# A change to a kernel

A Trainium2 kernel in Tile for eight cores. Each change is traced through the code before it is run; then its result is given, and at the end why.

## The inputs

From the reference program:

~~~python
kernel_name = 'mk_sandwich_d1_jaxref_r4_d23767'
_drawn_inputs = setup_float32
def setup_float32(seed: int=0):
    np.random.seed(seed)
    _w = jnp.asarray
    def _L0_attn_setup():
        import jax, jax.numpy as jnp
        import numpy as np
        def log_g(x):
            return jnp.where(x >= 0, jnp.log(jax.nn.relu(x) + 0.5), -jax.nn.softplus(-x))
        key = jax.random.key(0)
        k1, k2, k3 = jax.random.split(key, 3)
        B, S, D = (4, 1024, 512)
        D_INNER = int(D * 1.5)
        x = jax.random.normal(k1, (B, S, D), dtype=jnp.float32)
        w_hg = jax.random.normal(k2, (D, 2 * D_INNER), dtype=jnp.float32) * D ** (-0.5)
        w_out = jax.random.normal(k3, (D_INNER, D), dtype=jnp.float32) * D_INNER ** (-0.5)
        return {'x': x, 'w_hg': w_hg, 'w_out': w_out}
    _L0_attn_in = _L0_attn_setup()
    def _L0_ffn_setup():
        import jax, jax.numpy as jnp
        import numpy as np
        NUM_EXPERTS = 8
        TOP_K = 2
        EMB = 512
        MLP = 1024
        B, S = (4, 256)
        key = jax.random.key(0)
        ks = jax.random.split(key, 5)
        scale_x = 1.0
        return {'x': jax.random.normal(ks[0], (B, S, EMB), dtype=jnp.float32), 'gate_kernel': jax.random.normal(ks[1], (EMB, NUM_EXPERTS), dtype=jnp.float32) / np.sqrt(EMB), 'w0_kernel': jax.random.normal(ks[2], (NUM_EXPERTS, EMB, MLP), dtype=jnp.float32) / np.sqrt(EMB), 'w1_kernel': jax.random.normal(ks[3], (NUM_EXPERTS, EMB, MLP), dtype=jnp.float32) / np.sqrt(EMB), 'wo_kernel': jax.random.normal(ks[4], (NUM_EXPERTS, MLP, EMB), dtype=jnp.float32) / np.sqrt(MLP)}
    _L0_ffn_in = _L0_ffn_setup()
    _d = {'L0_attn_x': _L0_attn_in['x'], 'L0_attn_w_hg': _L0_attn_in['w_hg'], 'L0_attn_w_out': _L0_attn_in['w_out'], 'L0_ffn_gate_kernel': _L0_ffn_in['gate_kernel'], 'L0_ffn_w0_kernel': _L0_ffn_in['w0_kernel'], 'L0_ffn_w1_kernel': _L0_ffn_in['w1_kernel'], 'L0_ffn_wo_kernel': _L0_ffn_in['wo_kernel']}
    _x0 = _d['L0_attn_x']
    _d['L0_attn_x'] = jax.random.normal(jax.random.fold_in(jax.random.key(0), 1), (2, 1024, 512), dtype=_x0.dtype)
    del _x0
    return _d
def setup_float32(seed=0):
    import zlib
    import numpy as np
    out = dict(_drawn_inputs(seed))
    spreads = {}
    factors = {}
    for name, (base, spread) in spreads.items():
        noise = np.random.default_rng([zlib.crc32(name.encode()), seed]).standard_normal(out[name].shape)
        drawn = base * np.exp(spread * noise) if base else spread * noise
        out[name] = jnp.asarray(drawn.astype(out[name].dtype))
    for name, factor in factors.items():
        out[name] = (out[name] * factor).astype(out[name].dtype)
    return out
def setup_inputs():
    return {k: jnp.asarray(v).astype(jnp.bfloat16) for k, v in setup_float32(0).items()}
~~~

## The kernel

This version passes the check below.

~~~python
import numpy as np
from concourse import dve_ops, mybir
import concourse.bass as bass
from concourse.libnrt import PhysicalAddress, get_dma_mask_from_physical, logical_to_physical_core_id
BF = mybir.dt.bfloat16
F16 = mybir.dt.float16
F32 = mybir.dt.float32
I32 = mybir.dt.int32
U32 = mybir.dt.uint32
ALU = mybir.AluOpType
ACT = mybir.ActivationFunctionType
ET = mybir.EngineType
RG = [list(range(8))]
EPS = 1e-5
DEPTH = 4
NE = 4
W = 512
BIG = 3.38e38
LOADS = (9, 20)
YW = 768
def input_shard_spec():
    return {
        "L0_attn_x": ("core_a", ("core_b", "hbm"), None),
        "L0_ffn_w0_kernel": ("hbm", None, None),
        "L0_ffn_w1_kernel": ("hbm", None, None),
        "L0_ffn_wo_kernel": ("hbm", None, None),
    }
def kernel(tc, ins, outs):
    nc = tc.nc
    pe = nc.tensor
    x_in = ins["L0_attn_x"]
    whg_in = ins["L0_attn_w_hg"]
    wout_in = ins["L0_attn_w_out"]
    g_in = ins["L0_ffn_gate_kernel"]
    w0_in, w1_in, wo_in = ins["L0_ffn_w0_kernel"], ins["L0_ffn_w1_kernel"], ins["L0_ffn_wo_kernel"]
    out = outs[0]
    ctab = np.zeros((8, 20), np.float32)
    for c in range(8):
        for s in range(8):
            m = 1.0 if (s // 4 == c // 4 and s % 4 < c % 4) else 0.0
            ctab[c, s] = m
            ctab[c, 8 + s] = 1.0 - m
        ctab[c, 16:20] = NE * (c % 2) + np.arange(NE)
    ctab_t = nc.inline_tensor(ctab, name="ctab")
    sb_cm = tc.sbuf_pool(name="sb", bufs=1)
    sb = sb_cm.__enter__()
    at_cm = tc.sbuf_pool(name="at", bufs=1)
    ps_cm = tc.psum_pool(name="ps", bufs=1)
    ps = ps_cm.__enter__()
    at = at_cm.__enter__()
    chain = []
    def load(dst, src):
        d = nc.sync.dma_start(out=dst, in_=src)
        if len(chain) >= DEPTH:
            tc.add_manual_dep(d.ins, chain[-DEPTH].ins.name, mybir.DependencyInfo(mybir.DependencyClass.Sync, mybir.DependencyReason.DATA), reason="pace")
        chain.append(d)
    x_sb = sb.tile([128, 2, 512], BF, name="x_sb")
    nc.sync.dma_start(out=x_sb[:, 0], in_=x_in[0, 0:128])
    nc.scalar.dma_start(out=x_sb[:, 1], in_=x_in[0, 128:256])
    whg = at.tile([128, 4, 1536], BF, name="whg")
    whg_v = whg_in.rearrange("(k p) e -> p k e", p=128)
    for lo in (0, 384):
        nc.sync.dma_start(out=whg[:, :, lo:lo + 384], in_=whg_v[:, :, lo:lo + 384])
        nc.sync.dma_start(out=whg[:, :, 768 + lo:1152 + lo], in_=whg_v[:, :, 768 + lo:1152 + lo])
    wout = at.tile([128, 6, 512], BF, name="wout")
    nc.sync.dma_start(out=wout[:], in_=wout_in.rearrange("(k p) d -> p k d", p=128))
    gk = sb.tile([128, 4, 8], BF, name="gk")
    nc.sync.dma_start(out=gk[:], in_=g_in.rearrange("(k p) e -> p k e", p=128))
    pid = nc.sync.partition_id()
    cm = sb.tile([128, 20], F32, name="cm")
    nc.sync.dma_start(out=cm[:], in_=ctab_t[bass.ds(pid, 1), :].to_broadcast([128, 20]))
    wts, walls, pieces = [], [], []
    for e in range(NE):
        wall = sb.tile([128, 24, 512], BF, name=f"wall_{e}")
        walls.append(wall)
        w0 = wall[:, 0:8].rearrange("p (k a) m -> p k (a m)", a=2)
        w1 = wall[:, 8:16].rearrange("p (k a) m -> p k (a m)", a=2)
        wo = wall[:, 16:24]
        for dst, srcw in ((w0, w0_in[e]), (w1, w1_in[e]), (wo, wo_in[e])):
            n = dst.shape[1]
            sv = srcw.rearrange("(k p) m -> p k m", p=128)
            for q in range(4):
                pieces.append((dst[:, q * n // 4:(q + 1) * n // 4], sv[:, q * n // 4:(q + 1) * n // 4]))
        wts.append((w0, w1, wo))
    def load_weights(lo, hi, after=None):
        for i in range(lo, hi):
            load(*pieces[i])
            if after is not None:
                tc.add_manual_dep(chain[-1].ins, after.ins.name, mybir.DependencyInfo(mybir.DependencyClass.Sync, mybir.DependencyReason.DATA), reason="pace")
    load_weights(0, LOADS[0])
    hb = [ps.tile([128, 512], F32, name=f"hb{i}") for i in range(4)]
    yb = [ps.tile([128, 512], F32, name=f"yb{i}") for i in range(2)]
    G = ps.tile([128, 512], F32, name="G")
    CP = ps.tile([128, 512], F32, name="CP")
    H0 = CP[:].bitcast(F16)[:, 0:512].rearrange("p (a b) -> p a b", a=4)
    H = [H0, yb[1][:].bitcast(F16)[:, 0:512].rearrange("p (a b) -> p a b", a=4)]
    zb = sb.tile([128, 512], BF, name="zb")
    nc.vector.memset(zb[:], 0.0)
    def warm(n, rhs):
        for _ in range(n):
            pe.matmul(hb[3][:, 0:rhs.shape[1]], zb[:, 0:128], rhs, start=True, stop=True, skip_group_check=True)
    for z in (G, CP):
        pe.matmul(z[:], zb[:, 0:128], zb[:], start=True, stop=True, skip_group_check=True)
    warm(7, zb[:])
    tiny = sb.tile([128, 1], F32, name="tiny")
    nc.vector.memset(tiny[:], 0.0)
    epst = sb.tile([128, 1], F32, name="epst")
    nc.vector.memset(epst[:], EPS)
    nc.scalar.activation(tiny[:], tiny[:], ACT.Sqrt)
    ebase = sb.tile([128, 4], F32, name="ebase")
    nc.vector.memset(ebase[:], float(np.e))
    cx = sb.tile([128, 2, 5], F32, name="cx")
    c0 = sb.tile([128, 2, 5], F32, name="c0")
    nc.vector.memset(c0[:], 1.0)
    nc.vector.memset(c0[:, :, 0:1], 0.0)
    nc.vector.memset(cx[:], 0.0)
    mone = sb.tile([128, 4], F32, name="mone")
    nc.vector.memset(mone[:], -1.0)
    zeros = sb.tile([128, 256], F32, name="zeros")
    nc.vector.memset(zeros[:], 0.0)
    onesf = sb.tile([128, 9], F32, name="onesf")
    nc.vector.memset(onesf[:], 1.0)
    ones16 = sb.tile([128, 128], F16, name="ones16")
    nc.gpsimd.memset(ones16[:], 1.0)
    id16 = sb.tile([128, 128], F16, name="id16")
    nc.gpsimd.affine_select(out=id16[:], in_=ones16[:], pattern=[[-1, 128]], compare_op=ALU.is_equal, fill=0.0, base=0, channel_multiplier=1)
    ones = sb.tile([128, 128], BF, name="ones")
    nc.gpsimd.memset(ones[:], 1.0)
    tri = sb.tile([128, 128], BF, name="tri")
    nc.gpsimd.affine_select(out=tri[:], in_=ones[:], pattern=[[1, 128]], compare_op=ALU.is_gt, fill=0.0, base=0, channel_multiplier=-1)
    idb = sb.tile([128, 128], BF, name="idb")
    nc.gpsimd.affine_select(out=idb[:], in_=ones[:], pattern=[[-1, 128]], compare_op=ALU.is_equal, fill=0.0, base=0, channel_multiplier=1)
    def std(mv, nm):
        sd = sb.tile([128, 1], F32, name=f"sd_{nm}")
        nc.scalar.activation(sd[:], mv[:, 1:2], ACT.Sqrt, bias=epst[:])
        return sd
    def recip(sd, nm):
        rs = sb.tile([128, 1], F32, name=f"rs_{nm}")
        nc.vector.reciprocal(rs[:], sd[:])
        return rs
    def table(func, after):
        return nc.scalar.activation(tiny[:], after, func, scale=0.0, bias=epst[:])
    x1s = sb.tile([128, 2, 512], F32, name="x1s")
    x2n = sb.tile([128, 2, 512], F16, name="x2n")
    xpe = sb.tile([128, 2, 512], F16, name="xpe")
    ypo = sb.tile([128, 2, 512], BF, name="ypo")
    ype = sb.tile([128, 2, 512], BF, name="ype")
    xo = sb.tile([128, 2, 512], BF, name="xo")
    every = walls[0][:, 0:16].rearrange("p (r t) d -> p r t d", t=2)
    recv = sb.tile([48, 256], F16, name="recv")
    lgm = sb.tile([128, 2, 8], F32, name="lgm")
    lgo = sb.tile([128, 2, 8], F32, name="lgo")
    shift = sb.tile([128, 2], F32, name="shift")
    posm = sb.tile([128, 4, NE], F32, name="posm")
    w12 = sb.tile([128, 4, 2], F32, name="w12")
    slot = sb.tile([128, 4, 2], F32, name="slot")
    cnt_i = sb.tile([1, 16], I32, name="cnt_i")
    off_i = sb.tile([1, 16], I32, name="off_i")
    yp = [[sb.tile([128, 2, YW], BF, name=f"yp{h}{i}") for i in range(2)] for h in range(2)]
    mkz = sb.tile([128, 8, NE], BF, name="mkz")
    nc.vector.memset(mkz[:], 0.0)
    sA = sb.tile([128, 6, 9], F32, name="sA")
    sH = sb.tile([128, 6, 9], F32, name="sH")
    nc.vector.memset(sA[:], 0.0)
    nc.vector.memset(sH[:], 0.0)
    def to_pair(cc, dst, srcap, sem):
        for arm in tc.SwitchCoreId([ET.Pool], n=128):
            pa = PhysicalAddress.from_phys(arm.pa.phys ^ 1)
            cc.remote_dma(dst, srcap, remote_sem=sem, pid=pa.pnc, routing_id=pa.rid, dma_engine_mask=0xFFFF)
        cc.wait_inc(sem, 16, acquire=[dst])
    cc_cm = tc.collective(replica_groups=RG, shared_outs=[recv[:], xpe[:], lgo[:]], sems=3)
    cc = cc_cm.__enter__()
    xnT = at.tile([128, 4, 256], F16, name="xnT")
    mvs, sds = [], []
    for t in range(2):
        st = sb.tile([128, 6], F32, name=f"st_x{t}")
        mv = sb.tile([128, 2], F32, name=f"mv_x{t}")
        nc.vector.bn_stats(st[:], x_sb[:, t])
        nc.vector.bn_aggr(mv[:], st[:])
        mvs.append(mv)
        sds.append(std(mv, f"x{t}"))
    table(ACT.Sigmoid, sds[1][:])
    for t in range(2):
        mv, rs = mvs[t], recip(sds[t], f"x{t}")
        xn = sb.tile([128, 512], F16, name=f"xn{t}")
        nc.vector.tensor_scalar(out=xn[:], in0=x_sb[:, t], scalar1=mv[:, 0:1], scalar2=rs[:], op0=ALU.subtract, op1=ALU.mult)
        for k in range(4):
            pe.transpose(H[t][:, k], xn[:, k * 128:(k + 1) * 128], id16[:])
        (nc.scalar.copy if t == 0 else nc.vector.tensor_copy)(xnT[:, :, t * 128:(t + 1) * 128], H[t])
    hl = at.tile([128, 6, 256], F16, name="hl")
    Ac = at.tile([128, 6, 256], F16, name="Ac")
    with tc.sbuf_pool(name="sc", bufs=3) as sc:
        A_, S_, V_ = {}, {}, {}
        def scanA(j):
            nc.vector.tensor_tensor_scan(out=Ac[:, j], data0=A_[j][:], data1=zeros[:], initial=1.0, op0=ALU.mult, op1=ALU.add)
        def scanH(j):
            nc.vector.tensor_tensor_scan(out=hl[:, j], data0=A_[j][:], data1=V_[j][:], initial=0.0, op0=ALU.mult, op1=ALU.add)
        def gv(j):
            hg, sg, g = S_[j]
            if j in VEC:
                nc.vector.scalar_tensor_tensor(out=g[:], in0=hg[:, 0], scalar=0.5, in1=sg[:, 0], op0=ALU.add, op1=ALU.max)
            v = sc.tile([128, 256], F32, name="v")
            nc.gpsimd.tensor_tensor(out=v[:], in0=g[:], in1=sg[:, 1], op=ALU.mult)
            V_[j] = v
        VEC = (0, 4, 5)
        order = {0: ["A0", "g0"], 1: ["A1", "h0"], 2: ["A2", "h1"], 3: ["A3", "h2"], 4: ["g4", "A4"], 5: ["g5", "h3", "A5", "h4", "h5"]}
        with tc.manual_schedule(engines={ET.DVE}):
            for j in range(6):
                hg = hb[j % 4][:].rearrange("p (s c) -> p s c", s=2)
                for s in range(2):
                    for k in range(4):
                        pe.matmul(hg[:, s], whg[:, k, s * 768 + j * 128:s * 768 + (j + 1) * 128], xnT[:, k], start=(k == 0), stop=(k == 3), skip_group_check=True)
                a = sc.tile([128, 256], F32, name="a", bufs=6)
                nc.scalar.activation(a[:], hg[:, 1], ACT.Sigmoid, scale=-1.0)
                A_[j] = a
                sg = sc.tile([128, 2, 256], F32, name="sg")
                g = sc.tile([128, 256], F32, name="g")
                S_[j] = (hg, sg, g)
                if j not in VEC:
                    rl = sc.tile([128, 256], F32, name="rl")
                    ng = sc.tile([128, 256], F32, name="ng")
                    nc.scalar.activation(ng[:], hg[:, 0], ACT.Relu, scale=-1.0)
                    nc.scalar.activation(rl[:], hg[:, 0], ACT.Relu)
                    nc.scalar.activation(sg[:, 1], hg[:, 1], ACT.Sigmoid)
                    nc.scalar.activation(sg[:, 0], ng[:], ACT.Sigmoid, scale=-1.0)
                    nc.gpsimd.tensor_tensor(out=g[:], in0=rl[:], in1=sg[:, 0], op=ALU.add)
                    gv(j)
                else:
                    last_a = nc.scalar.activation(sg[:], hg, ACT.Sigmoid)
                for op in order[j]:
                    {"A": scanA, "h": scanH, "g": gv}[op[0]](int(op[1]))
    pe.transpose(H0[0:6, 0], Ac[:, :, 255], id16[:])
    pe.transpose(H0[0:6, 1], hl[:, :, 255], id16[:])
    endsT = sb.tile([6, 256], F16, name="endsT")
    ecp = nc.vector.tensor_copy(endsT[:], H0[0:6, 0:2].rearrange("p a b -> p (a b)"))
    warm(12, hl[:, 5])
    inc = cc.remote_dma_broadcast_einops(recv[:], endsT[:], remote_sem=cc.sems[0], repeat="R p f -> S (R p) f")
    cc.wait_inc(cc.sems[0], inc, acquire=[recv[:]])
    def later(ins_):
        tc.add_manual_dep(ins_.ins, ecp.ins.name, mybir.DependencyInfo(mybir.DependencyClass.Sync, mybir.DependencyReason.DATA), reason="idle time")
    iota1 = sb.tile([128, 512], F16, name="iota1")
    later(nc.gpsimd.iota(iota1[:], pattern=[[1, 512]], base=1, channel_multiplier=0, allow_small_or_imprecise_dtypes=True))
    sp = table(ACT.Sqrt, sds[1][:])
    tc.add_manual_dep(sp.ins, last_a.ins.name, mybir.DependencyInfo(mybir.DependencyClass.Sync, mybir.DependencyReason.DATA), reason="table")
    for q in range(4):
        yz = nc.scalar.copy(yp[q // 2][q % 2][:].rearrange("p d s -> p (d s)").rearrange("p (a b) -> p a b", b=512), zb[:].unsqueeze(1).to_broadcast([128, 3, 512]))
        tc.add_manual_dep(yz.ins, last_a.ins.name, mybir.DependencyInfo(mybir.DependencyClass.Sync, mybir.DependencyReason.DATA), reason="idle time")
    for t in range(2):
        for j in range(6):
            pe.matmul(yb[t][:], hl[:, j, t * 128:(t + 1) * 128], wout[:, j], start=(j == 0), stop=False, skip_group_check=True)
    for i in range(2):
        pe.transpose(H0[:, i, 0:48], recv[:, i * 128:(i + 1) * 128], id16[0:48, 0:48])
    for _ in range(4):
        pe.matmul(hb[3][:], recv[:, 0:128], zb[0:48, :], start=True, stop=True, skip_group_check=True)
    rv = [H0[:, i, 0:48].rearrange("p (r i) -> p i r", r=8) for i in range(2)]
    cm_m = cm[:, 0:8].unsqueeze(1).to_broadcast([128, 6, 8])
    cm_n = cm[:, 8:16].unsqueeze(1).to_broadcast([128, 6, 8])
    nc.vector.tensor_tensor(out=sA[:, :, 1:9], in0=rv[0], in1=cm_n, op=ALU.max)
    nc.vector.tensor_tensor(out=sH[:, :, 1:9], in0=rv[1], in1=cm_m, op=ALU.mult)
    hin = sb.tile([128, 6, 9], F32, name="hin")
    hs = nc.vector.tensor_tensor_scan(out=hin[:].rearrange("p a b -> p (a b)"), data0=sA[:].rearrange("p a b -> p (a b)"), data1=sH[:].rearrange("p a b -> p (a b)"), initial=0.0, op0=ALU.mult, op1=ALU.add)
    load_weights(LOADS[0], LOADS[1], hs)
    Ah = at.tile([128, 6, 256], F16, name="Ah")
    for j in range(6):
        if True:
            nc.vector.tensor_scalar(out=Ah[:, j], in0=Ac[:, j], scalar1=hin[:, j, 8:9], scalar2=None, op0=ALU.mult)
    for t in range(2):
        for j in range(6):
            pe.matmul(yb[t][:], Ah[:, j, t * 128:(t + 1) * 128], wout[:, j], start=False, stop=(j == 5), skip_group_check=True)
    warm(14, Ah[:, 5])
    x2T = at.tile([128, 2, 4, 128], F16, name="x2T")
    TB = [z[:].bitcast(F16)[:, 0:256].rearrange("p (a b) -> p a b", a=2) for z in (CP, G, hb[0], hb[1])]
    def tpose(t, h):
        for k in range(2):
            pe.transpose(TB[2 * t + h][:, k], x2n[:, t, (2 * h + k) * 128:(2 * h + k + 1) * 128], id16[:])
        (nc.scalar.copy if h == 0 else nc.vector.tensor_copy)(x2T[:, t, 2 * h:2 * h + 2], TB[2 * t + h])
    def logits(t):
        lp = (hb[2], yb[0])[t][:, 0:8]
        for k in range(4):
            pe.matmul(lp, x2T[:, t, k], gk[:, k], start=(k == 0), stop=(k == 3), skip_group_check=True)
        nc.scalar.copy(lgm[:, t], lp)
    def bn(t, srcap, nm):
        st = sb.tile([128, 6], F32, name=f"st_{nm}{t}")
        nc.vector.bn_stats(st[:], srcap)
        return st
    def ag(t, st, nm):
        mv = sb.tile([128, 2], F32, name=f"mv_{nm}{t}")
        nc.vector.bn_aggr(mv[:], st[:])
        return mv, std(mv, f"{nm}{t}")
    def resid(t, rs):
        nc.vector.scalar_tensor_tensor(out=x1s[:, t], in0=yb[t][:], scalar=rs[:], in1=x_sb[:, t], op0=ALU.mult, op1=ALU.add)
    def norm(t, mv2, rs2):
        nc.vector.tensor_scalar(out=x2n[:, t], in0=x1s[:, t], scalar1=mv2[:, 0:1], scalar2=rs2[:], op0=ALU.subtract, op1=ALU.mult)
    with tc.manual_schedule(engines={ET.DVE}):
        mo0, so0 = ag(0, bn(0, yb[0][:], "o"), "o")
        ro0 = recip(so0, "o0")
        resid(0, ro0)
        mo1, so1 = ag(1, bn(1, yb[1][:], "o"), "o")
        by0 = bn(0, x1s[:, 0], "y")
        ro1 = recip(so1, "o1")
        my0, sy0 = ag(0, by0, "y")
        resid(1, ro1)
        ry0 = recip(sy0, "y0")
        by1 = bn(1, x1s[:, 1], "y")
        norm(0, my0, ry0)
        my1, sy1 = ag(1, by1, "y")
        ry1 = recip(sy1, "y1")
        norm(1, my1, ry1)
        h0, h1 = (mo0, ro0), (mo1, ro1)
    table(ACT.Silu, ry1[:])
    to_pair(cc, xpe[:], x2n[:], cc.sems[1])
    for t, hh in ((0, h0), (1, h1)):
        nc.gpsimd.tensor_tensor(out=shift[:, t:t + 1], in0=hh[0][:, 0:1], in1=hh[1][:], op=ALU.mult)
    with tc.manual_schedule(engines={ET.PE}):
        for t in range(2):
            for h in range(2):
                tpose(t, h)
        for t in range(2):
            logits(t)
    to_pair(cc, lgo[:], lgm[:], cc.sems[2])
    mx = sb.tile([128, 4, 8], F32, name="mx")
    ix = sb.tile([128, 4, 8], U32, name="ix")
    for t in range(4):
        lg = (lgm if t < 2 else lgo)[:, t % 2]
        mxi = nc.vector.max(mx[:, t], lg)
        nc.vector.max_index(ix[:, t], mx[:, t], lg)
    load_weights(LOADS[1], 12 * NE, mxi)
    dd = sb.tile([128, 4], F32, name="dd")
    nc.gpsimd.tensor_tensor(out=dd[:], in0=mx[:, :, 1], in1=mx[:, :, 0], op=ALU.subtract)
    nc.gpsimd.tensor_tensor(out=dd[:], in0=ebase[:], in1=dd[:], op=ALU.pow)
    den = sb.tile([128, 4], F32, name="den")
    nc.gpsimd.tensor_scalar(out=den[:], in0=dd[:], scalar1=1.0, scalar2=None, op0=ALU.add)
    nc.gpsimd.tensor_tensor(out=w12[:, :, 0], in0=den[:], in1=mone[:], op=ALU.pow)
    nc.gpsimd.tensor_tensor(out=w12[:, :, 1], in0=dd[:], in1=w12[:, :, 0], op=ALU.mult)
    mjj = sb.tile([128, 4, 2, NE], BF, name="mjj")
    nc.vector.tensor_tensor(out=mjj[:], in0=cm[:, 16:20].unsqueeze(1).unsqueeze(1).to_broadcast([128, 4, 2, NE]), in1=ix[:, :, 0:2].unsqueeze(3).to_broadcast([128, 4, 2, NE]), op=ALU.is_equal)
    mk = mkz[:, 4:8]
    nc.vector.tensor_tensor(out=mk, in0=mjj[:, :, 0], in1=mjj[:, :, 1], op=ALU.add)
    rp = G[:, 32:56].rearrange("p (t e) -> p t e", t=6)
    for s_ in range(1, 5):
        pe.matmul(rp[:, 0:5], ones[:], mkz[:, 4 - s_:9 - s_], start=(s_ == 1), stop=False, skip_group_check=True)
    pe.matmul(rp[:, 0:4], tri[:], mk, start=False, stop=True, skip_group_check=True)
    for i in range(2):
        pe.matmul(rp[:, 5], ones[:], mk[:, i], start=(i == 0), stop=(i == 1), skip_group_check=True)
    for _ in range(1):
        pe.matmul(hb[3][0:32, :], mkz[:].rearrange("p a b -> p (a b)"), zb[:], start=True, stop=True, skip_group_check=True)
    nc.vector.scalar_tensor_tensor(out=posm[:], in0=rp[:, 0:4], scalar=1.0, in1=mk, op0=ALU.add, op1=ALU.mult)
    nc.vector.tensor_scalar(out=cnt_i[:, 0:4], in0=rp[0:1, 4], scalar1=1.0, scalar2=None, op0=ALU.max)
    rsb = sb.tile([128, 6, NE], F32, name="rsb")
    nc.vector.tensor_copy(rsb[:], rp)
    xt = [x2n[:, 0], x2n[:, 1], xpe[:, 0], xpe[:, 1]]
    cc_cm.__exit__(None, None, None)
    at_cm.__exit__(None, None, None)
    ff_cm = tc.sbuf_pool(name="ff", bufs=2)
    ff = ff_cm.__enter__()
    srs = {}
    def shapes(eng, first, cols, n, top, nm):
        regs = [eng.alloc_register(f"{nm}{i}") for i in range(n)]
        eng.load(regs, cnt_i[0:1, cols:cols + n])
        rs_ = [eng.shape_register(first + i) for i in range(n)]
        cs = [eng.snap(r, donate=True, min_val=1, max_val=top) for r in regs]
        for i in range(0, n, 4):
            eng.move_shape(rs_[i:i + 4], [[(1, c), (1, 1), (1, 1), (1, 1)] for c in cs[i:i + 4]])
        for i, sr in enumerate(rs_):
            srs[eng, first + i] = sr
    def dyn(eng, i, ap):
        return ap.shape_from_register(srs[eng, i])
    shapes(pe, 0, 0, 1, W, "cntp")
    shapes(nc.scalar, 0, 0, 4, W, "cnta")
    aux = [yb[0], yb[1], G, CP]
    axn = [0]
    lb = hb
    lbn = [0]
    def onehot(e, t, P):
        o, i = P[t][:], iota1[:]
        if e > 0:
            o, i = dyn(nc.vector, e, o), dyn(nc.vector, e, i)
        nc.vector.tensor_scalar(out=o, in0=i, scalar1=posm[:, t, e:e + 1], scalar2=None, op0=ALU.is_equal)
    def onehots():
        return [ff.tile([128, W], BF, name=f"P{t}") for t in range(4)]
    def bank():
        axn[0] += 1
        return aux[axn[0] % 4]
    def gather(e, P, d, xg):
        z = bank()
        for t in range(4):
            pe.matmul(dyn(pe, e, z[:]), xt[t][:, d * 128:(d + 1) * 128], dyn(pe, e, P[t][:]), start=(t == 0), stop=(t == 3), skip_group_check=True)
        def evac():
            if d % 2 == 0:
                nc.scalar.activation(dyn(nc.scalar, e, xg[:, d]), dyn(nc.scalar, e, z[:]), ACT.Copy)
            else:
                nc.vector.tensor_copy(dyn(nc.vector, e, xg[:, d]), dyn(nc.vector, e, z[:]))
        return evac
    muls = []
    pend = []
    def flush():
        for f in pend:
            f()
        pend.clear()
    def L1(e, xg, fill):
        w0, w1, _ = wts[e]
        hT = ff.tile([128, 8, W], BF, name="hT")
        for m in range(8):
            h = [lb[lbn[0] % 4], lb[(lbn[0] + 1) % 4]]
            lbn[0] += 2
            for s, wt in ((0, w0), (1, w1)):
                for k in range(4):
                    pe.matmul(dyn(pe, e, h[s][:]), wt[:, k, m * 128:(m + 1) * 128], dyn(pe, e, xg[:, k]), start=(k == 0), stop=(k == 3), skip_group_check=True)
            sl_ = ff.tile([128, W], BF, name="sl", bufs=3)
            nc.scalar.activation(dyn(nc.scalar, e, sl_[:]), dyn(nc.scalar, e, h[0][:]), ACT.Silu)
            mul = nc.vector.custom_op(dve_ops.TENSOR_MUL_SAT, out=dyn(nc.vector, e, hT[:, m]), in0=dyn(nc.vector, e, sl_[:]), in1=dyn(nc.vector, e, h[1][:]), s0=BIG, s1=-BIG)
            muls.append(mul)
            flush()
            for f in fill.get(m, ()):
                r_ = f()
                if r_ is not None:
                    pend.append(r_)
        return hT
    def L2(e, hT, d):
        wo = wts[e][2]
        z = bank()
        for k in range(8):
            pe.matmul(dyn(pe, e, z[:]), wo[:, k, d * 128:(d + 1) * 128], dyn(pe, e, hT[:, k]), start=(k == 0), stop=(k == 7), skip_group_check=True)
        def evac(regions=(1, 0)):
            cp, off = (nc.scalar.copy, offa) if d % 2 == 0 else (nc.vector.tensor_copy, offv)
            if 1 in regions:
                cp(yp[1][d % 2][:, d // 2, bass.ds(off[4 + e], 256)], z[:, bass.ds(off[8 + e], 256)])
            if 0 in regions:
                cp(yp[0][d % 2][:, d // 2, bass.ds(off[e], 256)], z[:, 0:256])
        return evac
    P0 = onehots()
    for t in range(4):
        onehot(0, t, P0)
    shapes(nc.vector, 0, 0, 4, W, "cntv")
    xgs = [ff.tile([128, 4, W], BF, name="xg", bufs=4) for _ in range(4)]
    g0 = [bank() for _ in range(4)]
    for t in range(4):
        for d in range(4):
            pe.matmul(dyn(pe, 0, g0[d][:]), xt[t][:, d * 128:(d + 1) * 128], dyn(pe, 0, P0[t][:]), start=(t == 0), stop=(t == 3), skip_group_check=True)
    for d in range(4):
        nc.scalar.activation(dyn(nc.scalar, 0, xgs[0][:, d]), dyn(nc.scalar, 0, g0[d][:]), ACT.Copy)
    incl = sb.tile([128, 2, 5], F32, name="incl")
    def prep_offsets():
        nc.vector.tensor_copy(cx[:, 0, 1:5], rsb[:, 5])
        nc.vector.tensor_tensor(out=cx[:, 1, 1:5], in0=rsb[:, 4], in1=rsb[:, 5], op=ALU.subtract)
        nc.vector.tensor_tensor_scan(out=incl[:].rearrange("p a b -> p (a b)"), data0=c0[:].rearrange("p a b -> p (a b)"), data1=cx[:].rearrange("p a b -> p (a b)"), initial=0.0, op0=ALU.mult, op1=ALU.add)
        nc.vector.tensor_copy(off_i[:, 0:8].rearrange("p (a b) -> p a b", a=2), incl[0:1, :, 0:4])
        nc.vector.tensor_copy(off_i[:, 8:12], rsb[0:1, 5])
        fl = sb.tile([1, 2], F32, name="fl")
        nc.vector.tensor_tensor(out=fl[:, 0:1], in0=incl[0:1, 0, 4:5], in1=incl[0:1, 1, 4:5], op=ALU.max)
        nc.vector.tensor_scalar(out=fl[:, 1:2], in0=fl[:, 0:1], scalar1=384.0, scalar2=511.0, op0=ALU.is_gt, op1=ALU.mult)
        nc.vector.tensor_scalar(out=cnt_i[:, 4:5], in0=fl[:, 1:2], scalar1=1.0, scalar2=None, op0=ALU.add)
        nc.vector.tensor_scalar(out=cnt_i[:, 5:6], in0=fl[:, 1:2], scalar1=127.0 / 511.0, scalar2=1.0, op0=ALU.mult, op1=ALU.add)
    def prep_slots():
        gs = sb.tile([128, 4, NE], F32, name="gs")
        nc.vector.scalar_tensor_tensor(out=gs[:, 0:2], in0=rsb[:, 0:2], scalar=1.0, in1=incl[:, 0, 0:4].unsqueeze(1).to_broadcast([128, 2, NE]), op0=ALU.add, op1=ALU.add)
        bB = sb.tile([128, NE], F32, name="bB")
        nc.vector.tensor_tensor(out=bB[:], in0=incl[:, 1, 0:4], in1=rsb[:, 5], op=ALU.subtract)
        nc.vector.scalar_tensor_tensor(out=gs[:, 2:4], in0=rsb[:, 2:4], scalar=1.0, in1=bB[:].unsqueeze(1).to_broadcast([128, 2, NE]), op0=ALU.add, op1=ALU.add)
        gm = sb.tile([128, 4, 2, NE], F32, name="gm")
        nc.vector.tensor_tensor(out=gm[:], in0=gs[:].unsqueeze(2).to_broadcast([128, 4, 2, NE]), in1=mjj[:], op=ALU.mult)
        nc.vector.reduce_sum(slot[:].unsqueeze(3), gm[:], axis=mybir.AxisListType.X)
    def offsets(eng, cols, n, top, nm):
        rg = [eng.alloc_register(f"{nm}{e}") for e in range(n)]
        eng.load(rg, off_i[0:1, cols:cols + n])
        return [eng.snap(r, donate=True, min_val=0, max_val=top[i // 4]) for i, r in enumerate(rg)]
    offa, offv = [], []
    def prep_regs():
        offa.extend(offsets(nc.scalar, 0, 12, (512, 512, 256), "offa"))
        offv.extend(offsets(nc.vector, 0, 12, (512, 512, 256), "offv"))
        shapes(pe, 1, 1, 5, W, "cntq")
        shapes(nc.vector, 4, 4, 1, W, "widv")
    C = ff.tile([128, 4, 4, 128], F16, name="C", bufs=1)
    pas = {}
    def cmat(t):
        pa = ff.tile([128, 512], F16, name="pa", bufs=4)
        pb = ff.tile([128, 512], F16, name="pb", bufs=4)
        for j, q in enumerate((pa, pb)):
            nc.vector.tensor_scalar(out=q[:], in0=iota1[:], scalar1=slot[:, t, j:j + 1], scalar2=w12[:, t, j:j + 1], op0=ALU.is_equal, op1=ALU.mult)
        nc.gpsimd.tensor_tensor(out=pa[:], in0=pa[:], in1=pb[:], op=ALU.add)
        pas[t] = pa
    def ctrans(t):
        z = bank()
        for q in range(4):
            pe.matmul(z[:, q * 128:(q + 1) * 128], pas[t][:, q * 128:(q + 1) * 128], idb[:], start=True, stop=True, skip_group_check=True)
        return lambda: (nc.scalar.copy if t % 2 == 0 else nc.vector.tensor_copy)(C[:, t].rearrange("p a b -> p (a b)"), z[:])
    hts = []
    Ps = [P0, onehots(), None, None]
    prep_offsets()
    ysl = walls[1][:, 0:8].rearrange("p (h s) d -> p h s d", h=2)
    acc = [z[:] for z in hb]
    def ytrans(h, sl, z):
        for d in range(4):
            o, i = z[:, d * 128:(d + 1) * 128], idb[:]
            if sl == 3:
                o, i = dyn(pe, 5, o), dyn(pe, 5, i)
            pe.matmul(o, yp[h][d % 2][:, d // 2, sl * 128:(sl + 1) * 128], i, start=True, stop=True, skip_group_check=True)
        if sl == 3:
            nc.vector.tensor_copy(dyn(nc.vector, 4, ysl[:, h, sl]), dyn(nc.vector, 4, z[:]))
        else:
            (nc.scalar.copy if sl % 2 == 0 else nc.vector.tensor_copy)(ysl[:, h, sl], z[:])
    def combine(t):
        for sl in range(4):
            o, r = acc[t], ysl[:, t // 2, sl]
            if sl == 3:
                o, r = dyn(pe, 4, o), dyn(pe, 4, r)
            pe.matmul(o, C[:, t, sl], r, start=(sl == 0), stop=False, skip_group_check=True)
    def idadd(t):
        pe.matmul(acc[t], idb[:], ype[:, t], start=False, stop=True, skip_group_check=True)
    with tc.manual_schedule(engines={ET.PE, ET.DVE, ET.Activation}):
        for e in range(4):
            fill = {m: [] for m in range(8)}
            if e < 3:
                for d in range(4):
                    fill[d + (3 if e == 0 else 0)].append(lambda e=e, d=d: gather(e + 1, Ps[e + 1], d, xgs[e + 1]))
            if e > 0:
                for d in range(4):
                    fill[d + (0 if e == 3 else 4)].append(lambda e=e, d=d: L2(e - 1, hts[e - 1], d))
            if e == 0:
                for t in range(4):
                    fill[1].append(lambda t=t: onehot(1, t, Ps[1]))
                fill[2].append(prep_regs)
                fill[7].append(prep_slots)
            if e < 2:
                Ps[e + 2] = onehots()
                for t in range(4):
                    fill[4 + t].append(lambda e=e, t=t: onehot(e + 2, t, Ps[e + 2]))
            if e == 2:
                c2_cm = tc.collective(replica_groups=RG, shared_outs=[ype[:], walls[0][:]], sems=10)
                c2 = c2_cm.__enter__()
                for t in range(4):
                    fill[2 * t].append(lambda t=t: cmat((t + 2) % 4))
            if e == 3:
                for t in range(4):
                    fill[4 + t].append(lambda t=t: ctrans((t + 2) % 4))
            hts.append(L1(e, xgs[e], fill))
        table(ACT.Sqrt, hts[3][:, 7, 0:1])
        flush()
        ev = [L2(3, hts[3], d) for d in range(4)]
        for f in ev:
            f((1,))
        for sl in range(4):
            ytrans(1, sl, (hb[0], hb[1], hb[3], hb[0])[sl])
        for f in ev:
            f((0,))
        combine(2)
        nc.scalar.copy(ypo[:, 0], acc[2])
        combine(3)
        nc.vector.tensor_copy(ypo[:, 1], acc[3])
        for sl in range(4):
            ytrans(0, sl, bank())
        combine(0)
    to_pair(c2, ype[:, 0], ypo[:, 0], c2.sems[0])
    to_pair(c2, ype[:, 1], ypo[:, 1], c2.sems[1])
    with tc.manual_schedule(engines={ET.PE}):
        idadd(0)
        combine(1)
        idadd(1)
    ov = out.rearrange("b (q t p) d -> p (b q) t d", t=2, p=128)
    with tc.manual_schedule(engines={ET.DVE}):
        fs_, nbs, x2s = [], [], []
        def fnb(t):
            nb = sb.tile([128, 1], F32, name=f"nb{t}")
            nc.vector.scalar_tensor_tensor(out=nb[:], in0=fs_[t][0][:, 0:1], scalar=fs_[t][1][:], in1=shift[:, t:t + 1], op0=ALU.mult, op1=ALU.add)
            nbs.append(nb)
        def fx2(t):
            x2 = ff.tile([128, 512], F32, name="x2")
            nc.vector.scalar_tensor_tensor(out=x2[:], in0=acc[t], scalar=fs_[t][1][:], in1=x1s[:, t], op0=ALU.mult, op1=ALU.add)
            x2s.append(x2)
        def fxo(t):
            nc.vector.tensor_scalar(out=xo[:, t], in0=x2s[t][:], scalar1=nbs[t][:], scalar2=None, op0=ALU.subtract)
        for t in range(2):
            mf, sf = ag(t, bn(t, acc[t], "f"), "f")
            fs_.append((mf, recip(sf, f"f{t}")))
            fnb(t)
            fx2(t)
            fxo(t)
    for t in range(2):
        for arm in tc.SwitchCoreId([ET.Pool, ET.SP, ET.Activation], n=512):
            lgc = arm.logical
            r = lgc % 8
            par = arm.pa.node_id & 1
            phys = [logical_to_physical_core_id(lgc - r + q, par, trn_type="TRN2") for q in range(8)]
            bits = [bin(get_dma_mask_from_physical(phys[q], phys[0])).count("1") for q in range(1, 8)]
            if r:
                pa_ = PhysicalAddress.from_phys(phys[0], node_id=arm.pa.node_id)
                c2.remote_dma(every[:, r, t], xo[:, t], remote_sem=c2.sems[2 + 4 * t + r // 2], pid=pa_.pnc, routing_id=pa_.rid, dma_engine_mask=get_dma_mask_from_physical(arm.pa.phys, phys[0]))
            else:
                nc.sync.dma_start(out=ov[:, 0, t], in_=xo[:, t])
                for q in range(4):
                    lo = max(2 * q, 1)
                    c2.wait_inc(c2.sems[2 + 4 * t + q], sum(bits[lo - 1:2 * q + 1]), acquire=[every[:, lo:2 * q + 2, t]])
                    (nc.sync if q < 2 else nc.scalar).dma_start(out=ov[:, lo:2 * q + 2, t], in_=every[:, lo:2 * q + 2, t])
    c2_cm.__exit__(None, None, None)
    ff_cm.__exit__(None, None, None)
    ps_cm.__exit__(None, None, None)
    sb_cm.__exit__(None, None, None)
~~~

## The check

Each version is built for the chip and then run in the instruction-level simulator with its race detector on. The run must end, and the outputs must be finite and agree with the reference within bounds. A version can fail by a data race, a semaphore race, a deadlock, NaN or inf, wrong values, a read of memory that it has not written, or a refusal by the build. The simulator fills memory that was never written with NaN and refuses most reads of bytes that still belong to an earlier tile. Tile gives a tile its slot at its first write; tiles of one tag take their slots in the order in which the code first writes them, while other ready work may be reordered; a deadlock over slots is found when the kernel is built.

## Change 1, to the kernel above

~~~diff
--- before.py
+++ after.py
@@ -154,11 +154,11 @@
     posm = sb.tile([128, 4, NE], F32, name="posm")
     w12 = sb.tile([128, 4, 2], F32, name="w12")
     slot = sb.tile([128, 4, 2], F32, name="slot")
-    cnt_i = sb.tile([1, 16], I32, name="cnt_i")
+    cnt_i = sb.tile([1, 32], I32, name="cnt_i")
     off_i = sb.tile([1, 16], I32, name="off_i")
     yp = [[sb.tile([128, 2, YW], BF, name=f"yp{h}{i}") for i in range(2)] for h in range(2)]
-    mkz = sb.tile([128, 8, NE], BF, name="mkz")
-    nc.vector.memset(mkz[:], 0.0)
+    mk = sb.tile([128, 4, NE], BF, name="mk")
+    posf = sb.tile([128, 2], F32, name="posf")
     sA = sb.tile([128, 6, 9], F32, name="sA")
     sH = sb.tile([128, 6, 9], F32, name="sH")
     nc.vector.memset(sA[:], 0.0)
@@ -307,7 +307,6 @@
         ry1 = recip(sy1, "y1")
         norm(1, my1, ry1)
         h0, h1 = (mo0, ro0), (mo1, ro1)
-    table(ACT.Silu, ry1[:])
     to_pair(cc, xpe[:], x2n[:], cc.sems[1])
     for t, hh in ((0, h0), (1, h1)):
         nc.gpsimd.tensor_tensor(out=shift[:, t:t + 1], in0=hh[0][:, 0:1], in1=hh[1][:], op=ALU.mult)
@@ -318,6 +317,7 @@
         for t in range(2):
             logits(t)
     to_pair(cc, lgo[:], lgm[:], cc.sems[2])
+    table(ACT.Silu, lgm[:, 1, 0:1])
     mx = sb.tile([128, 4, 8], F32, name="mx")
     ix = sb.tile([128, 4, 8], U32, name="ix")
     for t in range(4):
@@ -334,20 +334,25 @@
     nc.gpsimd.tensor_tensor(out=w12[:, :, 1], in0=dd[:], in1=w12[:, :, 0], op=ALU.mult)
     mjj = sb.tile([128, 4, 2, NE], BF, name="mjj")
     nc.vector.tensor_tensor(out=mjj[:], in0=cm[:, 16:20].unsqueeze(1).unsqueeze(1).to_broadcast([128, 4, 2, NE]), in1=ix[:, :, 0:2].unsqueeze(3).to_broadcast([128, 4, 2, NE]), op=ALU.is_equal)
-    mk = mkz[:, 4:8]
-    nc.vector.tensor_tensor(out=mk, in0=mjj[:, :, 0], in1=mjj[:, :, 1], op=ALU.add)
-    rp = G[:, 32:56].rearrange("p (t e) -> p t e", t=6)
-    for s_ in range(1, 5):
-        pe.matmul(rp[:, 0:5], ones[:], mkz[:, 4 - s_:9 - s_], start=(s_ == 1), stop=False, skip_group_check=True)
-    pe.matmul(rp[:, 0:4], tri[:], mk, start=False, stop=True, skip_group_check=True)
+    nc.vector.tensor_tensor(out=mk[:], in0=mjj[:, :, 0], in1=mjj[:, :, 1], op=ALU.add)
+    rp = G[:, 32:60].rearrange("p (t e) -> p t e", t=7)
+    rf = G[:, 60:62]
+    def count(o, w, i, start=False, stop=False):
+        pe.matmul(o, w[:], i, start=start, stop=stop, skip_group_check=True)
+    count(rp[:, 0:4], tri, mk[:], start=True)
+    count(rp[:, 1:4:2], ones, mk[:, 0:3:2], stop=True)
+    count(rf, tri, mk[:, 2:4, 0], start=True)
+    count(rf[:, 1:2], ones, mk[:, 2, 0:1])
     for i in range(2):
-        pe.matmul(rp[:, 5], ones[:], mk[:, i], start=(i == 0), stop=(i == 1), skip_group_check=True)
-    for _ in range(1):
-        pe.matmul(hb[3][0:32, :], mkz[:].rearrange("p a b -> p (a b)"), zb[:], start=True, stop=True, skip_group_check=True)
-    nc.vector.scalar_tensor_tensor(out=posm[:], in0=rp[:, 0:4], scalar=1.0, in1=mk, op0=ALU.add, op1=ALU.mult)
-    nc.vector.tensor_scalar(out=cnt_i[:, 0:4], in0=rp[0:1, 4], scalar1=1.0, scalar2=None, op0=ALU.max)
-    rsb = sb.tile([128, 6, NE], F32, name="rsb")
-    nc.vector.tensor_copy(rsb[:], rp)
+        count(rf, ones, mk[:, i, 0:1].to_broadcast([128, 2]), stop=(i == 1))
+    for i in range(4):
+        count(rp[:, 6], ones, mk[:, i], start=(i == 0), stop=(i == 3))
+    for i in range(2):
+        count(rp[:, 4:6], ones, mk[:, i:i + 3:2], start=(i == 0), stop=(i == 1))
+    nc.vector.scalar_tensor_tensor(out=posm[:], in0=rp[:, 0:4], scalar=1.0, in1=mk[:], op0=ALU.add, op1=ALU.mult)
+    nc.vector.scalar_tensor_tensor(out=posf[:], in0=rf, scalar=1.0, in1=mk[:, 2:4, 0], op0=ALU.add, op1=ALU.mult)
+    nc.vector.tensor_scalar(out=cnt_i[:, 0:16].rearrange("p (e k) -> p k e", k=4)[:, 0:3], in0=rp[0:1, 4:7], scalar1=1.0, scalar2=None, op0=ALU.max)
+    rsb = sb.tile([128, 7, NE], F32, name="rsb")
     xt = [x2n[:, 0], x2n[:, 1], xpe[:, 0], xpe[:, 1]]
     cc_cm.__exit__(None, None, None)
     at_cm.__exit__(None, None, None)
@@ -365,39 +370,46 @@
             srs[eng, first + i] = sr
     def dyn(eng, i, ap):
         return ap.shape_from_register(srs[eng, i])
-    shapes(pe, 0, 0, 1, W, "cntp")
-    shapes(nc.scalar, 0, 0, 4, W, "cnta")
+    shapes(pe, 2, 2, 1, W, "cntp")
+    shapes(nc.scalar, 2, 2, 1, W, "cnta")
     aux = [yb[0], yb[1], G, CP]
     axn = [0]
     lb = hb
     lbn = [0]
     def onehot(e, t, P):
-        o, i = P[t][:], iota1[:]
+        o, i = P[t][:], iota1[:, 0:P[t].shape[1]]
         if e > 0:
-            o, i = dyn(nc.vector, e, o), dyn(nc.vector, e, i)
-        nc.vector.tensor_scalar(out=o, in0=i, scalar1=posm[:, t, e:e + 1], scalar2=None, op0=ALU.is_equal)
+            o, i = dyn(nc.vector, 4 * e + t // 2, o), dyn(nc.vector, 4 * e + t // 2, i)
+        p = posf[:, t - 2:t - 1] if e == 0 and t > 1 else posm[:, t, e:e + 1]
+        nc.vector.tensor_scalar(out=o, in0=i, scalar1=p, scalar2=None, op0=ALU.is_equal)
     def onehots():
-        return [ff.tile([128, W], BF, name=f"P{t}") for t in range(4)]
+        return [ff.tile([128, 256], BF, name=f"P{t}") for t in range(4)]
     def bank():
         axn[0] += 1
         return aux[axn[0] % 4]
-    def gather(e, P, d, xg):
+    def gather(e, P, d):
         z = bank()
         for t in range(4):
-            pe.matmul(dyn(pe, e, z[:]), xt[t][:, d * 128:(d + 1) * 128], dyn(pe, e, P[t][:]), start=(t == 0), stop=(t == 3), skip_group_check=True)
+            h = t // 2
+            pe.matmul(dyn(pe, 4 * e + h, z[:, h * 256:(h + 1) * 256]), xt[t][:, d * 128:(d + 1) * 128], dyn(pe, 4 * e + h, P[t][:]), start=(t % 2 == 0), stop=(t % 2 == 1), skip_group_check=True)
         def evac():
+            xg = xgs[e][d % 2]
             if d % 2 == 0:
-                nc.scalar.activation(dyn(nc.scalar, e, xg[:, d]), dyn(nc.scalar, e, z[:]), ACT.Copy)
+                nc.scalar.activation(dyn(nc.scalar, 4 * e, xg[:, d // 2, 0:256]), dyn(nc.scalar, 4 * e, z[:, 0:256]), ACT.Copy)
+                nc.scalar.copy(xg[:, d // 2, bass.ds(offa[8 + e], 256)], z[:, 256:512])
             else:
-                nc.vector.tensor_copy(dyn(nc.vector, e, xg[:, d]), dyn(nc.vector, e, z[:]))
+                nc.vector.tensor_copy(dyn(nc.vector, 4 * e, xg[:, d // 2, 0:256]), dyn(nc.vector, 4 * e, z[:, 0:256]))
+                nc.vector.tensor_copy(xg[:, d // 2, bass.ds(offv[8 + e], 256)], z[:, 256:512])
         return evac
+    def T(e):
+        return 4 * e + 2
     muls = []
     pend = []
     def flush():
         for f in pend:
             f()
         pend.clear()
-    def L1(e, xg, fill):
+    def L1(e, fill):
         w0, w1, _ = wts[e]
         hT = ff.tile([128, 8, W], BF, name="hT")
         for m in range(8):
@@ -405,10 +417,10 @@
             lbn[0] += 2
             for s, wt in ((0, w0), (1, w1)):
                 for k in range(4):
-                    pe.matmul(dyn(pe, e, h[s][:]), wt[:, k, m * 128:(m + 1) * 128], dyn(pe, e, xg[:, k]), start=(k == 0), stop=(k == 3), skip_group_check=True)
+                    pe.matmul(dyn(pe, T(e), h[s][:]), wt[:, k, m * 128:(m + 1) * 128], dyn(pe, T(e), xgs[e][k % 2][:, k // 2]), start=(k == 0), stop=(k == 3), skip_group_check=True)
             sl_ = ff.tile([128, W], BF, name="sl", bufs=3)
-            nc.scalar.activation(dyn(nc.scalar, e, sl_[:]), dyn(nc.scalar, e, h[0][:]), ACT.Silu)
-            mul = nc.vector.custom_op(dve_ops.TENSOR_MUL_SAT, out=dyn(nc.vector, e, hT[:, m]), in0=dyn(nc.vector, e, sl_[:]), in1=dyn(nc.vector, e, h[1][:]), s0=BIG, s1=-BIG)
+            nc.scalar.activation(dyn(nc.scalar, T(e), sl_[:]), dyn(nc.scalar, T(e), h[0][:]), ACT.Silu)
+            mul = nc.vector.custom_op(dve_ops.TENSOR_MUL_SAT, out=dyn(nc.vector, T(e), hT[:, m]), in0=dyn(nc.vector, T(e), sl_[:]), in1=dyn(nc.vector, T(e), h[1][:]), s0=BIG, s1=-BIG)
             muls.append(mul)
             flush()
             for f in fill.get(m, ()):
@@ -420,7 +432,7 @@
         wo = wts[e][2]
         z = bank()
         for k in range(8):
-            pe.matmul(dyn(pe, e, z[:]), wo[:, k, d * 128:(d + 1) * 128], dyn(pe, e, hT[:, k]), start=(k == 0), stop=(k == 7), skip_group_check=True)
+            pe.matmul(dyn(pe, T(e), z[:]), wo[:, k, d * 128:(d + 1) * 128], dyn(pe, T(e), hT[:, k]), start=(k == 0), stop=(k == 7), skip_group_check=True)
         def evac(regions=(1, 0)):
             cp, off = (nc.scalar.copy, offa) if d % 2 == 0 else (nc.vector.tensor_copy, offv)
             if 1 in regions:
@@ -428,35 +440,33 @@
             if 0 in regions:
                 cp(yp[0][d % 2][:, d // 2, bass.ds(off[e], 256)], z[:, 0:256])
         return evac
-    P0 = onehots()
+    P0 = [ff.tile([128, W], BF, name=f"Pf{t}", bufs=1) for t in range(4)]
     for t in range(4):
         onehot(0, t, P0)
-    shapes(nc.vector, 0, 0, 4, W, "cntv")
-    xgs = [ff.tile([128, 4, W], BF, name="xg", bufs=4) for _ in range(4)]
+    nc.vector.tensor_copy(rsb[:], rp)
+    shapes(nc.vector, 0, 0, 16, W, "cntv")
+    xgs = [[ff.tile([128, 2, W], BF, name=f"xg{i}", bufs=4) for i in range(2)] for _ in range(4)]
     g0 = [bank() for _ in range(4)]
     for t in range(4):
         for d in range(4):
-            pe.matmul(dyn(pe, 0, g0[d][:]), xt[t][:, d * 128:(d + 1) * 128], dyn(pe, 0, P0[t][:]), start=(t == 0), stop=(t == 3), skip_group_check=True)
+            pe.matmul(dyn(pe, T(0), g0[d][:]), xt[t][:, d * 128:(d + 1) * 128], dyn(pe, T(0), P0[t][:]), start=(t == 0), stop=(t == 3), skip_group_check=True)
     for d in range(4):
-        nc.scalar.activation(dyn(nc.scalar, 0, xgs[0][:, d]), dyn(nc.scalar, 0, g0[d][:]), ACT.Copy)
+        nc.scalar.activation(dyn(nc.scalar, T(0), xgs[0][d % 2][:, d // 2]), dyn(nc.scalar, T(0), g0[d][:]), ACT.Copy)
     incl = sb.tile([128, 2, 5], F32, name="incl")
     def prep_offsets():
-        nc.vector.tensor_copy(cx[:, 0, 1:5], rsb[:, 5])
-        nc.vector.tensor_tensor(out=cx[:, 1, 1:5], in0=rsb[:, 4], in1=rsb[:, 5], op=ALU.subtract)
+        nc.vector.tensor_copy(cx[:, :, 1:5], rsb[:, 4:6])
         nc.vector.tensor_tensor_scan(out=incl[:].rearrange("p a b -> p (a b)"), data0=c0[:].rearrange("p a b -> p (a b)"), data1=cx[:].rearrange("p a b -> p (a b)"), initial=0.0, op0=ALU.mult, op1=ALU.add)
         nc.vector.tensor_copy(off_i[:, 0:8].rearrange("p (a b) -> p a b", a=2), incl[0:1, :, 0:4])
-        nc.vector.tensor_copy(off_i[:, 8:12], rsb[0:1, 5])
+        nc.vector.tensor_copy(off_i[:, 8:12], rsb[0:1, 4])
         fl = sb.tile([1, 2], F32, name="fl")
         nc.vector.tensor_tensor(out=fl[:, 0:1], in0=incl[0:1, 0, 4:5], in1=incl[0:1, 1, 4:5], op=ALU.max)
         nc.vector.tensor_scalar(out=fl[:, 1:2], in0=fl[:, 0:1], scalar1=384.0, scalar2=511.0, op0=ALU.is_gt, op1=ALU.mult)
-        nc.vector.tensor_scalar(out=cnt_i[:, 4:5], in0=fl[:, 1:2], scalar1=1.0, scalar2=None, op0=ALU.add)
-        nc.vector.tensor_scalar(out=cnt_i[:, 5:6], in0=fl[:, 1:2], scalar1=127.0 / 511.0, scalar2=1.0, op0=ALU.mult, op1=ALU.add)
+        nc.vector.tensor_scalar(out=cnt_i[:, 16:17], in0=fl[:, 1:2], scalar1=1.0, scalar2=None, op0=ALU.add)
+        nc.vector.tensor_scalar(out=cnt_i[:, 17:18], in0=fl[:, 1:2], scalar1=127.0 / 511.0, scalar2=1.0, op0=ALU.mult, op1=ALU.add)
     def prep_slots():
         gs = sb.tile([128, 4, NE], F32, name="gs")
-        nc.vector.scalar_tensor_tensor(out=gs[:, 0:2], in0=rsb[:, 0:2], scalar=1.0, in1=incl[:, 0, 0:4].unsqueeze(1).to_broadcast([128, 2, NE]), op0=ALU.add, op1=ALU.add)
-        bB = sb.tile([128, NE], F32, name="bB")
-        nc.vector.tensor_tensor(out=bB[:], in0=incl[:, 1, 0:4], in1=rsb[:, 5], op=ALU.subtract)
-        nc.vector.scalar_tensor_tensor(out=gs[:, 2:4], in0=rsb[:, 2:4], scalar=1.0, in1=bB[:].unsqueeze(1).to_broadcast([128, 2, NE]), op0=ALU.add, op1=ALU.add)
+        for r_ in range(2):
+            nc.vector.scalar_tensor_tensor(out=gs[:, 2 * r_:2 * r_ + 2], in0=rsb[:, 2 * r_:2 * r_ + 2], scalar=1.0, in1=incl[:, r_, 0:4].unsqueeze(1).to_broadcast([128, 2, NE]), op0=ALU.add, op1=ALU.add)
         gm = sb.tile([128, 4, 2, NE], F32, name="gm")
         nc.vector.tensor_tensor(out=gm[:], in0=gs[:].unsqueeze(2).to_broadcast([128, 4, 2, NE]), in1=mjj[:], op=ALU.mult)
         nc.vector.reduce_sum(slot[:].unsqueeze(3), gm[:], axis=mybir.AxisListType.X)
@@ -468,8 +478,9 @@
     def prep_regs():
         offa.extend(offsets(nc.scalar, 0, 12, (512, 512, 256), "offa"))
         offv.extend(offsets(nc.vector, 0, 12, (512, 512, 256), "offv"))
-        shapes(pe, 1, 1, 5, W, "cntq")
-        shapes(nc.vector, 4, 4, 1, W, "widv")
+        shapes(pe, 4, 4, 14, W, "cntq")
+        shapes(nc.scalar, 4, 4, 12, W, "cntb")
+        shapes(nc.vector, 16, 16, 1, W, "widv")
     C = ff.tile([128, 4, 4, 128], F16, name="C", bufs=1)
     pas = {}
     def cmat(t):
@@ -493,17 +504,17 @@
         for d in range(4):
             o, i = z[:, d * 128:(d + 1) * 128], idb[:]
             if sl == 3:
-                o, i = dyn(pe, 5, o), dyn(pe, 5, i)
+                o, i = dyn(pe, 17, o), dyn(pe, 17, i)
             pe.matmul(o, yp[h][d % 2][:, d // 2, sl * 128:(sl + 1) * 128], i, start=True, stop=True, skip_group_check=True)
         if sl == 3:
-            nc.vector.tensor_copy(dyn(nc.vector, 4, ysl[:, h, sl]), dyn(nc.vector, 4, z[:]))
+            nc.vector.tensor_copy(dyn(nc.vector, 16, ysl[:, h, sl]), dyn(nc.vector, 16, z[:]))
         else:
             (nc.scalar.copy if sl % 2 == 0 else nc.vector.tensor_copy)(ysl[:, h, sl], z[:])
     def combine(t):
         for sl in range(4):
             o, r = acc[t], ysl[:, t // 2, sl]
             if sl == 3:
-                o, r = dyn(pe, 4, o), dyn(pe, 4, r)
+                o, r = dyn(pe, 16, o), dyn(pe, 16, r)
             pe.matmul(o, C[:, t, sl], r, start=(sl == 0), stop=False, skip_group_check=True)
     def idadd(t):
         pe.matmul(acc[t], idb[:], ype[:, t], start=False, stop=True, skip_group_check=True)
@@ -512,7 +523,7 @@
             fill = {m: [] for m in range(8)}
             if e < 3:
                 for d in range(4):
-                    fill[d + (3 if e == 0 else 0)].append(lambda e=e, d=d: gather(e + 1, Ps[e + 1], d, xgs[e + 1]))
+                    fill[d + (3 if e == 0 else 0)].append(lambda e=e, d=d: gather(e + 1, Ps[e + 1], d))
             if e > 0:
                 for d in range(4):
                     fill[d + (0 if e == 3 else 4)].append(lambda e=e, d=d: L2(e - 1, hts[e - 1], d))
@@ -533,7 +544,7 @@
             if e == 3:
                 for t in range(4):
                     fill[4 + t].append(lambda t=t: ctrans((t + 2) % 4))
-            hts.append(L1(e, xgs[e], fill))
+            hts.append(L1(e, fill))
         table(ACT.Sqrt, hts[3][:, 7, 0:1])
         flush()
         ev = [L2(3, hts[3], d) for d in range(4)]
~~~

### Trace

1. The diff, in order.
 - `cnt_i` grows to `[1, 32]`. `mkz` becomes `mk [128, 4, NE]`, and `posf [128, 2]` is new.
 - The `table(ACT.Silu, ...)` preload moves behind the logits.
 - The count matmuls in PSUM tile `G` are rewritten: `rp` is columns 32:60, `rf` is columns 60:62. One `hb[3]` warm matmul goes.
 - `posm`, `posf` and `cnt_i[:, 0:16]` are written from them. `rsb` has seven rows and is copied later.
 - Shape registers are renumbered `4e+k`. `P` tiles shrink to 256 columns, with `Pf` for expert 0. `xg` is split in two tiles.
 - `gather` works by halves and packs with `offa`/`offv`.
 - `prep_offsets`, `prep_slots` and `prep_regs` follow. Registers 16 and 17 replace 4 and 5.

2. Are the counts right? `count(rp[:, 0:4], tri, mk[:], start=True)` gives each tile's exclusive prefix. `count(rp[:, 1:4:2], ones, mk[:, 0:3:2])` adds tile 0 to tile 1 and tile 2 to tile 3. Positions are therefore inside a half. `rp[:, 4:6]` sums `mk[:, 0:3:2]` and `mk[:, 1:4:2]`: row 4 is tiles 0+1, row 5 is tiles 2+3. Row 6 sums all four. `rf` is the peer half's position for local expert 0, plus both own tiles. The values agree with their uses.

3. Do several starting groups in bank G destroy each other? The Trainium skill's PSUM page says that a first matmul clears the written-bits of the whole bank, not the data. In program order `rp[:, 0:4]` and its addition end before `rf` starts, `rf` ends before row 6, and row 6 before rows 4:6. No earlier group is added to after a later start, and the finished data stay.

4. Operands of the statistics: `posm` takes one PSUM input, `rp[:, 0:4]`, and SBUF `mk`. `posf` takes `rf` `[128, 2]` and `mk[:, 2:4, 0]` `[128, 2]`. Masked tokens get 0, which `iota1` (from 1) never matches. `mk` is written in full before its readers, so the lost `mkz` memset is not needed.

5. Silu move: `table(ACT.Silu, lgm[:, 1, 0:1])` depends on the second logits copy. That comes after the Sqrt uses in `std`, through `norm` and the transposes. It needs no new wait written by hand.

6. Who writes `cnt_i`? The write is `cnt_i[:, 0:16].rearrange("p (e k) -> p k e", k=4)[:, 0:3]`, from `rp[0:1, 4:7]`, shape `[1, 3, 4]`. Element `(k, e)` goes to column `4e+k`. For e=0 the columns are 0, 1, 2; for e=1 they are 4, 5, 6; for e=3 they are 12, 13, 14. `prep_offsets` writes 16 and 17. Question: does any load touch columns 3, 7, 11 or 15?

7. First loads: `shapes(pe, 2, 2, 1, W, "cntp")` and `shapes(nc.scalar, 2, 2, 1, W, "cnta")` read only column 2, which is written. Next comes `shapes(nc.vector, 0, 0, 16, W, "cntv")`. Inside, `eng.load(regs, cnt_i[0:1, cols:cols + n])` reads columns 0 to 15 in one piece, so 3, 7, 11 and 15 are among them. A search for another writer finds none: the tile is created with no memset, and the only other writes are columns 16:17 and 17:18. The widening to 32 initialises nothing.

8. Does it matter that registers 3, 7, 11 and 15 never shape an operand? The uses are `4*e + t // 2`, `4*e + h`, `4*e`, `T(e) = 4*e + 2`, 16 and 17, so their values never select data. But the memory read happens in the load, and `eng.snap(r, donate=True, min_val=1, max_val=top)` then declares each value to be 1 to 512. A never-written word holds the simulator's fill and not a count. The check names a read of unwritten memory as a failure by itself. The suspicion stands. `shapes(pe, 4, 4, 14, ...)` repeats it at 7, 11 and 15, and `shapes(nc.scalar, 4, 4, 12, ...)` likewise.

9. Remaining: gather packing. For e=1, d=0, `z[:, 0:256]` is accumulated from t=0,1 and `z[:, 256:512]` from t=2,3; the second start comes after the first half is complete. `evac` writes columns 0 up to the own count (at least 1), then 256 columns at `offa[8 + e]`, the own count from `rsb[0:1, 4]`. The offset is at most 256, so the end is at most 512. The total in `T(e)` is own plus peer, so every column that L1 reads was written. An own count of 0 writes column 0 first and has it overwritten at offset 0. The static 256-column PSUM read meets bytes beyond the peer count, but `yb` was filled by the output projection and `G`, `CP` by the zero matmuls.

10. Register timing: `prep_regs` is in `fill[2]` of e=0, the first `gather(1)` in `fill[3]`, and its `evac` runs at the flush of m=4. The offset lists are filled by then. `onehot(1, ...)` in `fill[1]` uses vector registers 4 and 5, loaded earlier.

11. Slots and offsets: `P` tags have two slots; `Ps[3]` takes over from `Ps[1]`, whose gather ran during e=0. `Pf` adds 4 KiB per partition, and the shorter `P` tiles return 4 KiB. In `prep_offsets`, `cx` rows take own and peer counts; in `prep_slots` the in-half positions no longer need the subtraction of `bB`. Slot numbers match those before.

12. `rsb` is copied before `g0` overwrites `G`, and the shared tile orders the two. The printed lines do not show the limit on shape registers, and the Trainium skill does not say.

13. Weighing: arithmetic, packing and slots hold. The one fault found is met on every schedule, at the vector engine's 16-word load before the first expert: four of its words have no writer. The forecast is a refused read of unwritten memory; the remaining doubt is whether a register load is held to that rule when the values go unused.

Verdict before the run: it reads memory that it has not written, or goes out of bounds (chance of passing: 22 in 100).

### Result

The version read memory that it had not written, or went out of bounds.

~~~text
concourse.bass_interp.WorkerFailure: Worker process crashed during simulation: 1 (exit code 1), 2 (exit code 1), 5 (exit code 1), 6 (exit code 1), 7 (exit code 1), 8 (exit code 1)
Worker 1 raised RuntimeError: Attempt to read data for sbuf tensor cnt_i_192 (id: 42) accessed memory that's partially uninitialized
(The other workers' errors are in this exception's `raised`, and on stderr.)
~~~

## Trying a fix

Step 7 found it: `cnt_i_192` in Worker 1's message is `cnt_i`, and "partially uninitialized" fits columns 3, 7, 11 and 15 of the 16-word load. The repair must write all four with counts from 1 to 512; that also serves the loads of step 8.

~~~diff
--- before.py
+++ after.py
@@ -353,4 +353,5 @@
     nc.vector.scalar_tensor_tensor(out=posf[:], in0=rf, scalar=1.0, in1=mk[:, 2:4, 0], op0=ALU.add, op1=ALU.mult)
     nc.vector.tensor_scalar(out=cnt_i[:, 0:16].rearrange("p (e k) -> p k e", k=4)[:, 0:3], in0=rp[0:1, 4:7], scalar1=1.0, scalar2=None, op0=ALU.max)
+    nc.vector.tensor_scalar(out=cnt_i[:, 0:16].rearrange("p (e k) -> p k e", k=4)[:, 3], in0=rp[0:1, 6], scalar1=1.0, scalar2=None, op0=ALU.max)
     rsb = sb.tile([128, 7, NE], F32, name="rsb")
     xt = [x2n[:, 0], x2n[:, 1], xpe[:, 0], xpe[:, 1]]
~~~

The two writes now fill columns 0 to 15, and `prep_offsets` fills 16 and 17, so every printed load of `cnt_i` reads written words. The fourth column repeats the total, at least 1 and at most 512, which keeps the bounds of `snap`. No space is added. The risk left is a second fault in the packing or the slots, which the stopped run never reached; the recount finds none. Chance of passing: 86 in 100.

The patched version passed the check.

The run confirms that the added write cures the fault within the check; the patched version was not run on a chip. It gives up no part of the change and costs one vector instruction. "The repair must write all four" is too strict: no operand uses registers 3, 7, 11 or 15, so loads in `shapes` that skip those columns would be another place to mend.

## Why change 1 failed

A register load reads every word of its range, and such a read of unwritten memory fails in the check even when the value shapes nothing. The rule comes from the check, and the message shows that a load is held to it. Before the change `cnt_i[:, 0:4]` was written without gaps, and `prep_offsets` wrote columns 4 and 5, so no load had a hole.

On a chip (not run) the four words would be whatever lay there, and `move_shape` would take them. No operand uses registers 3, 7, 11 or 15, so no data would be selected by them. Whether an out-of-range count in an unused shape register does harm was not tested.

The trace in hindsight. Steps 6 and 7 decided it, and both hold. Step 11's "`Pf` adds 4 KiB per partition" holds too: four tiles of 512 two-byte elements; the `P` tiles return four tags times two slots times 512 bytes, also 4 KiB. Step 13's open doubt, whether a load is held to the rule when its values go unused, is settled by the message: it is. Step 12's doubt about the number of shape registers is settled too, since the patched version keeps the same numbering and passed.

To carry over. When a table of counts is written with a strided pattern and read back by contiguous register loads, list the columns written and the columns loaded, and find a writer for every gap, or keep the gap out of the load, even where the loaded value is never used.
